# A change to a kernel

A Trainium2 kernel in raw Bass. Each change is traced through the code before it is run; then its result is given, and at the end why.

## The inputs

From the reference program:

~~~python
kernel_name = 'mk_recurrent_d2_jaxref_r8_8d0fa4'
~~~

The reference program's inputs, by name, type and shape:

~~~text
L0_attn_x: float32 [16, 256, 128]
L0_attn_Wq: float32 [128, 128]
L0_attn_Wk: float32 [128, 128]
L0_attn_Wv: float32 [128, 128]
L0_attn_Wf1: float32 [128, 16]
L0_attn_Wf2: float32 [16, 128]
L0_attn_Wbeta: float32 [128, 8]
L0_attn_Wog1: float32 [128, 16]
L0_attn_Wog2: float32 [16, 128]
L0_attn_norm_w: float32 [128]
L0_attn_Wo: float32 [128, 128]
L0_ffn_gate_w: float32 [64, 128]
L0_ffn_gate_bias: float32 [64]
L0_ffn_We_gate: float32 [64, 128, 64]
L0_ffn_We_up: float32 [64, 128, 64]
L0_ffn_We_down: float32 [64, 64, 128]
L0_ffn_Ws_gate: float32 [128, 64]
L0_ffn_Ws_up: float32 [128, 64]
L0_ffn_Ws_down: float32 [64, 128]
L1_attn_wq: float32 [128, 32]
L1_attn_bq: float32 [32]
L1_attn_wqc: float32 [32, 0]
L1_attn_bqc: float32 [0]
L1_attn_wqr: float32 [128, 128]
L1_attn_bqr: float32 [128]
L1_attn_wkv: float32 [128, 32]
L1_attn_bkv: float32 [32]
L1_attn_wkr: float32 [128, 128]
L1_attn_bkr: float32 [128]
L1_attn_wkc: float32 [32, 0]
L1_attn_bkc: float32 [0]
L1_attn_wv: float32 [32, 128]
L1_attn_bv: float32 [128]
L1_attn_wo: float32 [128, 128]
L1_attn_bo: float32 [128]
L1_ffn_gate: float32 [128, 16]
L1_ffn_W1: float32 [16, 128, 256]
L1_ffn_b1: float32 [16, 256]
L1_ffn_W2: float32 [16, 256, 128]
L1_ffn_b2: float32 [16, 128]
~~~

## The kernel

This version passes the check below. Parts that the changes do not touch are left out, as marked.

~~~python
from contextlib import ExitStack
import numpy as np
import concourse.bass as bass
from concourse import mybir
F32 = mybir.dt.float32
F32R = mybir.dt.float32r
BF16 = mybir.dt.bfloat16
ALU = mybir.AluOpType
ACT = mybir.ActivationFunctionType
AX = mybir.AxisListType
P = 128
B, N, D = 16, 256, 128
TP = 32
NT = N // TP
TOK = B * TP
NS = TOK // P
BS = P // TP
LN_EPS = 1e-5
H0, HD0 = 8, 16
# ... lines 20 to 26 left out
E0, F0, K0, G0, TG0 = 64, 64, 8, 8, 4
EG0 = E0 // G0
PAIRS = E0 // 2
ROUTE_SCALE = 2.5
NEG = -1e30
SLOTS = 3 * PAIRS + 2
STEPS = 9
H1, HD1, DC1 = 16, 8, 32
E1, F1, K1 = 16, 256, 3
class Count:
    def __init__(self, tile, per_tile):
        self.base, self.per_tile, self.n = tile * per_tile, per_tile, 0
    def next(self, k=1):
        self.n += k
# ... lines 41 to 47 stand in the diff
            return ctx.enter_context(nc.sbuf_tensor(name, shape, dt))
        ident = sb("ident", [P, P])
        onehot = sb("onehot", [P, E0])
        tri = sb("tri", [P, G0 * G0])
        bias64 = sb("bias64", [P, E0])
        eps = sb("eps", [P, 2])
        carrier = sb("carrier", [P, 1])
        wf1 = sb("wf1", [P, 2, HD0])
        wf1T = sb("wf1T", [HD0, 2, P])
        wf2 = sb("wf2", [HD0, 2, D])
        wbeta = sb("wbeta", [P, H0])
# ... lines 59 to 67 stand in the diff
        xn = sb("xn", [P, NS, D])
        stat = sb("stat", [P, 2, NS])
        xt_hi, xt_lo = ([sb(f"xt_{part}{i}", [P, TOK], F32R) for i in range(2)] for part in ("hi", "lo"))
        zs = sb("zs", [P, NS, ZW])
        biased = sb("biased", [P, NS, E0])
        top_of_group = sb("top_of_group", [P, NS * G0, 8])
        mine = sb("mine", [P, NS, G0])
        cmp_gt = sb("cmp_gt", [P, NS, G0, G0])
        masked = sb("masked", [P, NS, E0])
        top8 = sb("top8", [P, NS, 8])
        replaced = sb("replaced", [P, NS, E0])
# ... lines 79 to 88 stand in the diff
        g_out = zs[:, 1, 0:TOK].rearrange("p (s c) -> p s c", s=NS)
        zr = [sb(f"zr{i}", [P, TP, ZR]) for i in range(2)]
        prod = sb("prod", [P, TP, HD0])
        raws = sb("raws", [P, TP, 4, HD0])
        sums = sb("sums", [P, TP, 4])
        coef = sb("coef", [P, 6, TP])
        q_k = [sb(f"q_k{i}", [P, TP]) for i in range(2)]
        ynorm = sb("ynorm", [P, TP])
        products = sb("products", [P, 4, HD0, HD0])
        part = sb("part", [P, HD0, HD0])
        wp = products[:, :, :, :].rearrange("p a b c -> p (a b c)")[:, 0:ZW].rearrange("p (h c) -> p h c", h=H0)
        w3 = [sb(f"w3_{i}", [P, TP, HD0]) for i in range(2)]
        yo = sb("yo", [P, TP, HD0])
        rs = ctx.enter_context(nc.psum_tensor("rs", [P, 4, HD0, HD0], F32))
# ... lines 103 to 109 left out
        s_x = sem("x_loaded")
# ... lines 111 to 145 left out
        s_dn = sem("moe_hidden_used")
# ... lines 147 to 151 left out
        s_gst = sem("gate_stored")
# ... lines 153 to 164 left out
        s_yst = sem("y_stored")
# ... lines 166 to 174 left out
        UNITS = len(UNITS_AT)
# ... lines 176 to 184 left out
        CH = 16
# ... lines 186 to 188 left out
        def _(sp):
            xr = d["L0_attn_x"].rearrange("(s b) (t n) d -> t b n s d", b=BS, n=TP)
            def load_x(t):
                for b in range(BS):
                    src = xr[bass.ds(t, 1), b].rearrange("o n s d -> (o n) s d")
                    sp.dma_start(x_sb[TP * b:TP * (b + 1), :, :], src).then_inc(s_x, 16)
            load_x(0)
            sp.dma_start(ident[:, :], d["c_ident"]).then_inc(s_small, 16)
            sp.dma_start(onehot[:, :], d["c_onehot"]).then_inc(s_small, 16)
            sp.dma_start(tri[:, :], d["c_tri"].rearrange("(o c) -> o c", o=1).to_broadcast([P, G0 * G0])).then_inc(s_small, 16)
            sp.dma_start(bias64[:, :], d["L0_ffn_gate_bias"].rearrange("(o c) -> o c", o=1).to_broadcast([P, E0])).then_inc(s_small, 16)
# ... lines 200 to 204 left out
            for at, name in ((ZQ, "L0_attn_Wq"), (ZK, "L0_attn_Wk"), (ZV, "L0_attn_Wv")):
                sp.dma_start(wp[:, :, at:at + HD0], d[name].rearrange("i (h c) -> i h c", h=H0)).then_inc(s_small, 16)
            sp.dma_start(wbeta[:, :], d["L0_attn_Wbeta"]).then_inc(s_small, 16)
            names = ("L0_ffn_We_gate", "L0_ffn_We_up")
            def load_chunk(k):
# ... lines 210 to 212 left out
                dst = stages[k % 3]
                if w < 2:
                    src = d[names[w]][c * CH:(c + 1) * CH].rearrange("e i f -> i e f")
                    sp.dma_start(dst[:, 0:CH * F0].rearrange("p (e f) -> p e f", e=CH), src).then_inc(s_stage[k % 3], 16)
                else:
                    sp.dma_start(dst[:, 0:F0], d["L0_ffn_Ws_gate"]).then_inc(s_stage[k % 3], 16)
                    sp.dma_start(dst[:, F0:2 * F0], d["L0_ffn_Ws_up"]).then_inc(s_stage[k % 3], 16)
            for k in range(3):
                load_chunk(k)
            def pass_z(t, par, later):
                for s in range(NS):
# ... lines 224 to 226 left out
                    for b in range(BS):
                        if later and (s, b) == (0, 1):
                            sp.wait_ge(s_po, (t - 1) * POST)
                        sp.dma_start(z_dram[bass.ds(t, 1), s, b].rearrange("o h n c -> (o n) h c"),
                                     zs[TP * b:TP * (b + 1), s, :].rearrange("p (h c) -> p h c", h=H0)).then_inc(s_zst, 16)
                sp.wait_ge(s_zst, (t + 1) * (16 * NS * BS))
                sp.dma_start(zr[par][:, :, 0:ZC], z_dram[bass.ds(t, 1)].rearrange("o s b h n c -> (o s b h) n c")).then_inc(s_zld, 16)
            def store_gate(t):
                sp.wait_ge(s_g, t + 1)
                sp.dma_start(g_dram[bass.ds(t, 1)].rearrange("o s p c -> (o p) s c"), g_out).then_inc(s_gst, 16)
            def store_y(t):
                sp.wait_ge(s_yo, t + 1)
                sp.dma_start(y_dram[bass.ds(t, 1)].rearrange("o q n c -> (o q) n c"), yo[:, :, :]).then_inc(s_yst, 16)
# ... lines 240 to 242 left out
            sp.dma_start(wd[:, 0:PAIRS, :], d["L0_ffn_We_down"].rearrange("(p a) f n -> (a f) p n", a=2)).then_inc(s_wd, 16)
            sp.dma_start(wd[0:F0, PAIRS, :], d["L0_ffn_Ws_down"]).then_inc(s_wd, 16)
            sp.wait_ge(s_xc, 1)
            load_x(1)
            def tile(t, par, first, ahead, load):
# ... lines 248 to 251 left out
                if not ahead:
                    store_gate(t - 1)
                if load:
                    sp.wait_ge(s_xc, t + 2)
                    load_x(t + 2)
            tile(0, 0, True, True, True)
            with sp.Fori(0, NT // 2 - 2) as i:
                tile(i * 2 + 1, 1, False, True, True)
                tile(i * 2 + 2, 0, False, True, True)
# ... lines 261 to 268 stand in the diff
        def _(pool):
            pool.memset(eps[:, 0:1], LN_EPS).then_inc(s_eps, 1)
            pool.memset(eps[:, 1:2], RNN_EPS).then_inc(s_eps, 1)
            def products(t, par):
                q, k, f = (field(par, at) for at in (ZQ, ZK, ZF))
# ... lines 274 to 301 left out
            def gated(t, par):
                pool.wait_ge(s_yst, t * 16)
                pool.tensor_tensor(yo[:, :, :], field(par, VAL), wide(q_k[par][:, :], HD0), ALU.mult).then_inc(s_po, 1)
                pool.wait_ge(s_st, (t + 1) * (STEPS * TP))
# ... lines 306 to 314 left out
            for k, (w, c) in enumerate(chunks):
# ... lines 316 to 321 left out
                for m, (hi, lo, at, n, off) in enumerate(parts):
                    src = stages[k % 3][:, off:off + n]
                    pool.tensor_scalar(hi[:, at:at + n], src, 1.0, 1.0, ALU.mult, ALU.mult).then_inc(s_hi_tmp, 1)
                    pool.wait_ge(s_hi_tmp, k + 1 + m)
                    pool.tensor_tensor(lo[:, at:at + n], src, hi[:, at:at + n].bitcast(F32), ALU.subtract).then_inc(s_split, 1)
            def tile(t, par, first, ahead):
                for p in range(PAIRS + 1):
# ... lines 329 to 338 left out
                    if p < PAIRS:
                        if p > 0 or not first:
                            pool.wait_ge(s_h, t * (PAIRS + 1) + p)
                        pool.tensor_tensor(hid1[:, :], g, u, ALU.mult).then_inc(s_h1, 1)
                        pool.wait_ge(s_h1, t * PAIRS + (p + 1))
                        if p >= 2 or not first:
                            pool.wait_ge(s_dn, t * (PAIRS + 1) + (p - 1))
                        pool.tensor_tensor(hid[:, (p + par) % 2, :], hid1[:, :], c, ALU.mult).then_inc(s_h, 1)
                    else:
                        pool.wait_ge(s_dn, t * (PAIRS + 1) + (p - 1))
                        pool.tensor_tensor(hid[0:F0, (p + par) % 2, :], g[0:F0], u[0:F0], ALU.mult).then_inc(s_h, 1)
            tile(0, 0, True, True)
            with pool.Fori(0, NT // 2 - 1) as i:
# ... lines 352 to 357 stand in the diff
        def _(act):
            act.wait_ge(s_eps, 2)
            act.wait_ge(s_small, SMALL * 16)
            act.activation(wp[:, :, ZB], wbeta[:, :], ACT.Copy).then_inc(s_w12, 1)
            act.wait_ge(s_w1t_ps, 1)
            act.activation(wf1T[:, :, :], pb[0:HD0, 0, 0:2 * P].rearrange("p (a b) -> p a b", a=2), ACT.Copy).then_inc(s_w1t, 1)
            act.wait_ge(s_w12_ps, 1)
            for a, at in ((0, ZF), (1, ZG)):
                act.activation(wp[:, :, at:at + HD0], pb[:, 2, D * a:D * (a + 1)].rearrange("p (h c) -> p h c", h=H0),
                               ACT.Copy).then_inc(s_w12, 1)
            def norm(t):
# ... lines 369 to 371 left out
                act.activation(stat[:, 1, :], stat[:, 0, :], ACT.Sqrt, bias=eps[:, 0:1], scale=1.0 / D).then_inc(s_std, 1)
            def project(t, par, k, side):
# ... lines 374 to 379 left out
                if k == 0:
                    act.wait_ge(s_zst, t * (16 * NS * BS))
# ... lines 382 to 387 left out
            def gate_sums(t):
                act.wait_ge(s_dn, (t + 1) * (PAIRS + 1))
                act.wait_ge(s_zst, (t + 2) * (16 * NS * BS))
# ... lines 391 to 406 left out
            def key_norm(t):
                act.wait_ge(s_kk, t + 1)
                act.activation(root, sums[:, :, 0], ACT.Sqrt, bias=eps[:, 1:2]).then_inc(s_kn, 1)
            def out_norm(t):
                act.wait_ge(s_yy, t + 1)
                act.activation(ynorm[:, :], ynorm[:, :], ACT.Sqrt, bias=eps[:, 1:2], scale=1.0 / HD0).then_inc(s_yn, 1)
            def tile(t, par, first, ahead):
                if first:
                    act.wait_ge(s_split, len(chunks) + 1)
                for r in range(SLOTS):
# ... lines 417 to 426 left out
                    if ahead and what == 0 and p in UNITS_AT:
                        if p == UNITS_AT[3]:
                            act.wait_ge(s_gst, t * 16)
# ... lines 430 to 437 left out
                    if what == 0 and (p >= RING or not first):
                        act.wait_ge(s_h, t * (PAIRS + 1) + (p - RING + 1))
                    dst = (act_g, act_u, act_c)[what][0:n, p % RING, :]
                    act.activation(dst, pb[0:n, what, :], ACT.Silu if what == 0 else ACT.Copy).then_inc(s_ev, 1)
# ... lines 442 to 460 left out
        def _(pe):
# ... lines 462 to 475 left out
            def project(t, par, k, side):
                bank = pb[:, side, :]
                hi, lo = xt_hi[par], xt_lo[par]
# ... lines 479 to 504 left out
            def down(t, par, p):
# ... lines 506 to 518 left out
            def experts(t, par, first, ahead):
# ... lines 520 to 524 left out
                for p in range(PAIRS + 1):
# ... lines 526 to 542 left out
                    for what, (w_hi, w_lo) in enumerate(((wg_hi, wg_lo), (wu_hi, wu_lo))):
                        r = 3 * p + what
                        slot_free(r)
                        if p < PAIRS:
                            at = slice(2 * F0 * p, 2 * F0 * (p + 1))
                            last = split3(pb[:, what, :], w_hi[:, at], w_lo[:, at], xt_hi[par][:, :], xt_lo[par][:, :])
                        else:
                            at = slice(E0 * F0, (E0 + 1) * F0)
# ... lines 551 to 583 left out
        def _(dve):
# ... lines 585 to 625 left out
            def route(t, stage):
# ... lines 627 to 694 left out
                elif stage == 27:
                    after(57)
                    dve.tensor_copy(cws[:, :, 0:E0], chosen).then_inc(s_rt, 1)
                else:
                    after(58)
                    dve.tensor_tensor(cws[:, :, E0:2 * E0], chosen, cws[:, :, 0:E0].bitcast(F32), ALU.subtract).then_inc(s_cws, 1)
# ... lines 701 to 724 left out
            state, x1, x2 = (rs[:, j] for j in range(3))
            r, w1 = rs[:, 3, 0], rs[:, 3, 1]
# ... lines 727 to 739 left out
            def step(t, par, n, first, ahead):
                z = zr[par]
                at = t * (STEPS * TP) + STEPS * n
                two = lambda a: z[:, n, a:a + 2 * HD0].rearrange("p (j k) -> p j k", j=2).unsqueeze(2).to_broadcast([P, 2, HD0, HD0])
                row = lambda a: z[:, n:n + 1, a:a + HD0].to_broadcast([P, HD0, HD0])
# ... lines 745 to 747 left out
                dve.wait_ge(s_st, at)
                dve.tensor_tensor(products[:, 2:4], two(ZG), twice, ALU.mult).then_inc(s_st, 1)
                dve.tensor_tensor(products[:, 0:2], two(ZF), twice, ALU.mult).then_inc(s_st, 1)
                dve.wait_ge(s_st, at + 1)
                dve.tensor_reduce(rs[:, 3, 0:2], products[:, 2:4], AX.X, ALU.add).then_inc(s_st, 1)
                dve.wait_ge(s_st, at + 2)
                dve.tensor_reduce(w3[par][:, n, :], products[:, 1], AX.X, ALU.add).then_inc(s_st, 1)
                dve.wait_ge(s_st, at + 3)
                dve.tensor_tensor(r, r, z[:, n, VAL:VAL + HD0], ALU.add).then_inc(s_st, 1)
                dve.tensor_tensor(x1, row(ZA), over(w1, HD0), ALU.mult).then_inc(s_st, 1)
                dve.wait_ge(s_st, at + 5)
                dve.tensor_tensor(x2, row(ZK), over(r, HD0), ALU.mult).then_inc(s_st, 1)
                dve.wait_ge(s_st, at + 6)
                dve.tensor_tensor(part[:, :, :], products[:, 0], x1, ALU.add).then_inc(s_st, 1)
                between(t, par, n, 0, first, ahead)
                dve.wait_ge(s_st, at + 8)
                dve.tensor_tensor(state, part[:, :, :], x2, ALU.add).then_inc(s_st, 1)
# ... lines 765 to 780 left out
                coefficients(0, 0, stage)
            tile(0, 0, True, True)
            with dve.Fori(0, NT // 2 - 1) as i:
                tile(i * 2 + 1, 1, False, True)
                tile(i * 2 + 2, 0, False, True)
# ... lines 786 to 830 stand in the diff
        stat = sb("stat", [P, 5, NS])
        xt = [sb(f"xt{i}", [P, 2, TOK], F32R) for i in range(2)]
        rope = sb("rope", [P, 3, TOK])
        logits = sb("logits", [P, NS, E1])
        raw = sb("raw", [P, NS, E1])
# ... lines 836 to 839 left out
        gT = sb("gT", [P, TOK])
        HR = 4
        hid = sb("hid", [P, HR, TOK])
        acc = sb("acc", [P, NS, D])
        qb = [b[:, :].rearrange("p (h n) -> p h n", h=H1) for b in (big0, big1)]
        kr = xt[0][:, :, :].rearrange("p a n -> p (a n)"), wqk[:, :, :, :].rearrange("p a j n -> p (a j n)")
        rep = sb("rep", [P, 4, 4, P], F32R)
# ... lines 847 to 853 stand in the diff
        place = 0
        def carve(pattern, **sizes):
            nonlocal place
            n = int(np.prod(list(sizes.values())))
            place += n
            assert place <= E1 * F1
            return big2[:, place - n:place].rearrange(pattern, **sizes)
        ckv_b = carve("p (o n) -> p o n", o=1, n=N)[:, 0, :]
        VC = P // 4
        vp = [hid[:, 2 * i:2 * i + 2, :].rearrange("p k (h c) -> p k h c", h=H1) for i in range(2)]
        pt = carve("p (a n) -> p a n", a=4, n=3 * N)
        o_raw = rope[:, 0:2, :]
        rec = sb("rec", [P, 2, H1])
        o_tok = carve("p (k c) -> p k c", k=2, c=D)
        oT = carve("p (o n) -> p o n", o=1, n=N)[:, 0, :]
        x2b = xs[:, 0:2, :], xs[:, 2:4, :]
        g1b = gs[:, 0:2, :], gs[:, 2:4, :]
        prodb = ys[:, 0:2, :]
# ... lines 872 to 889 stand in the diff
        s_ln = sem("m_ln_chain")
        s_x2 = sem("m_x2_ready")
        s_x2st = sem("m_x2_stored")
        s_xc, s_sq, s_var, s_std, s_xn = (sem("m_" + n) for n in ("centred", "squared", "variance_summed", "std_ready", "normalised"))
        s_xt_ps, s_xth, s_xtl = sem("m_xT_in_psum"), sem("m_xT_hi_ready"), sem("m_xT_lo_ready")
# ... lines 895 to 944 left out
        UNITS = ["k"] * 2 + ["q_dve", "q_act"] + ["max0"] * 8 + ["max1"] * 8 + ["v", "mT"]
# ... lines 946 to 950 left out
        def read(b, i):
            if BY_ACT[i]:
                return s_ua_act, b * N_ACT + sum(BY_ACT[:i + 1])
            return s_ua_dve, b * N_DVE + (i + 1 - sum(BY_ACT[:i + 1]))
# ... lines 955 to 999 stand in the diff
                r = dst.rearrange("(s b) (t n) d -> t b n s d", b=BS, n=TP)
                for b in range(BS):
                    sp.dma_start(r[bass.ds(t, 1), b].rearrange("o n s d -> (o n) s d"), src[TP * b:TP * (b + 1)]).then_inc(signal, 16)
            def pass_x2(t, more):
                sp.wait_ge(s_x2, t + 1)
                store_tile(x2_dram, xs[:, :, :], t, s_x2st)
                if more:
                    sp.wait_ge(s_x2st, (t + 1) * (16 * BS))
                    sp.wait_ge(s_xc, t + 1)
                    load(t + 1)
            def store_gate(t):
                sp.wait_ge(s_g1, t + 1)
                store_tile(g1_dram, acc[:, :, :], t, s_g1st)
# ... lines 1013 to 1024 left out
            sp.wait_ge(s_x2st, NT * (16 * BS))
            sp.wait_ge(s_g1st, NT * 16 * BS)
# ... lines 1027 to 1032 left out
            def finish(b, par, more):
                sp.wait_ge(s_done, b + 1)
                sp.dma_start(out_dram[bass.ds(b, 1)].rearrange("o (k n) d -> n (o k) d", k=2), outb).then_inc(s_ost, 16)
                if more:
                    load_b(b + 2, par)
            with sp.Fori(0, B // 2 - 1) as i:
                for par in range(2):
                    finish(i * 2 + par, par, True)
            finish(B - 2, 0, False)
            finish(B - 1, 1, False)
# ... lines 1043 to 1052 stand in the diff
            pool.memset(ckvT[DC1:DC1 + 1, :, :], 1.0).then_inc(s_init, 1)
            pool.wait_ge(s_init, 10)
            with pool.Fori(0, NT) as t:
                at = bass.ds(t * TP, TP)
                for j, (hi, lo) in enumerate(((qh, ql), (kh, kl))):
                    pool.wait_ge(s_qkh, t * 2 + (j + 1))
                    pool.tensor_tensor(lo[:, :, at], rope[:, 2 * j, :].rearrange("p (b n) -> p b n", n=TP), hi[:, :, at].bitcast(F32), ALU.subtract).then_inc(s_qkl, 1)
            pool.wait_ge(s_w2o, NT * E1)
            pool.memset(ckv_b, 0.0).then_inc(s_init, 1)
            for i in range(2):
                pool.wait_ge(s_init, 11 + 2 * i)
                pool.memset(vp[i], 0.0).then_inc(s_init, 1)
                pool.wait_ge(s_init, 12 + 2 * i)
                pool.memset(vp[i][:, :, :, HD1:HD1 + 1], 1.0).then_inc(s_init, 1)
        @block.scalar
        def _(act):
            act.wait_ge(s_w, NW * 16)
# ... lines 1070 to 1074 left out
            act.wait_ge(s_init, 9)
            def front(t, par, stage):
# ... lines 1077 to 1082 left out
                elif stage == "sqrt":
                    act.wait_ge(s_var, t + 1)
                    act.activation(stat[:, 3, :], stat[:, 2, :], ACT.Sqrt, bias=eps[:, 0:1], scale=1.0 / D).then_inc(s_std, 1)
# ... lines 1086 to 1091 left out
            def tile(t, par, ahead):
                act.wait_ge(s_kv_ps, t + 1)
                act.wait_ge(s_w1s, 4)
                at = bass.ds(t * TP, TP)
                act.activation(ckvT[0:DC1, :, at], pb[0:DC1, 0, :].rearrange("p (b n) -> p b n", n=TP), ACT.Gelu,
                               bias=cols[0:DC1, 2 * E1 + 3:2 * E1 + 4]).then_inc(s_kv, 1)
                act.wait_ge(s_gT_ps, t + 1)
                act.activation(gT[0:E1, :], pb[0:E1, 1, :], ACT.Copy).then_inc(s_gT, 1)
                act.wait_ge(s_b2, t + 1)
                act.wait_ge(s_g1st, t * (16 * BS))
                act.activation(acc[:, :, :], pb[:, 7, :].rearrange("p (s c) -> p s c", s=NS), ACT.Copy).then_inc(s_acc0, 1)
                for r in range(2 * E1):
                    if r == 2:
                        for j in range(2):
                            act.wait_ge(s_rope_done, t * 2 + (j + 1))
                            act.activation(rope[:, 2 * j, :], rope[:, 2 * j, :], ACT.Gelu).then_inc(s_gelu, 1)
                    if r in (6, 8):
                        j = r // 2 - 3
                        act.wait_ge(s_gelu, t * 2 + (j + 1))
                        act.activation((qh, kh)[j][:, :, at], rope[:, 2 * j, :].rearrange("p (b n) -> p b n", n=TP), ACT.Copy).then_inc(s_qkh, 1)
# ... lines 1112 to 1126 left out
            def a_unit(b, par, i):
                if i == 0:
                    act.activation(ckv_b[0:DC1 + 1, :], ckvT[0:DC1 + 1, bass.ds(b, 1), :].rearrange("p o n -> p (o n)"), ACT.Copy).then_inc(s_ckb, 1)
                if not BY_ACT[i]:
                    return
                src = pb[:, i % 2, :]
                act.wait_ge(s_ua, b * NU + (i + 1))
                if UNITS[i] == "k":
                    act.activation(kr[par][:, 512 * i:512 * (i + 1)], src, ACT.Copy).then_inc(s_ua_act, 1)
# ... lines 1136 to 1145 left out
            def x_unit(b, par, u):
                act.wait_ge(s_st, b * XU + (u + 1))
                act.wait_ge(s_pv, b * (XU // 2) + max(u // 2 - 1, 0))
                at = 512 * (2 + 2 * (u % 2)) + N
# ... lines 1150 to 1177 left out
        def _(pe):
# ... lines 1179 to 1191 left out
            def front(t, par, stage):
                hi, lo = xt[par][:, 0, :], xt[par][:, 1, :]
# ... lines 1194 to 1216 left out
            def tile(t, par, ahead):
                hi, lo = xt[par][:, 0, :], xt[par][:, 1, :]
# ... lines 1219 to 1227 left out
                for e in range(E1 + 1):
                    if ahead and e in PE_AT:
                        front(t + 1, 1 - par, PE_AT[e])
                    if e < E1:
                        for a in range(2):
# ... lines 1233 to 1239 left out
                            at = slice(P * r, P * (r + 1))
# ... lines 1241 to 1263 left out
            def a_unit(b, par, i):
# ... lines 1265 to 1269 left out
                if u == "k" or u[0] == "q":
                    hi, lo, kind = (kh, kl, 2) if u == "k" else (qh, ql, 0)
# ... lines 1272 to 1323 left out
            def o_unit(b, i):
                if i == O_TB:
                    pe.wait_ge(s_raw, b + 1)
                    for g in range(4):
                        for k in range(2):
                            src = o_raw[:, g // 2, N * (g % 2) + P * k:N * (g % 2) + P * (k + 1)]
# ... lines 1330 to 1365 left out
        def _(dve):
            def over(ap, n):
                return ap.unsqueeze(len(ap.shape)).to_broadcast([*ap.shape, n])
            half = D // 2
            dve.wait_ge(s_w, NW * 16)
            dve.wait_ge(s_init, 9)
            for j in range(2):
                w, hi = wproj[:, j, :], wqk_hi[:, 2 * j, :]
                dve.tensor_copy(hi, w).then_inc(s_prep, 1)
                dve.tensor_scalar(wqk_hi[:, 2 * j + 1, 0:half], w[:, half:D], -1.0, None, ALU.mult).then_inc(s_prep, 1)
                dve.tensor_copy(wqk_hi[:, 2 * j + 1, half:D], w[:, 0:half]).then_inc(s_prep, 1)
                dve.wait_ge(s_prep, 6 * j + 3)
                whole = hi.bitcast(F32)
                dve.tensor_tensor(wqk_lo[:, 2 * j, :], w, whole, ALU.subtract).then_inc(s_prep, 1)
                dve.tensor_tensor(wqk_lo[:, 2 * j + 1, 0:half], whole[:, half:D], w[:, half:D], ALU.subtract).then_inc(s_prep, 1)
                dve.tensor_tensor(wqk_lo[:, 2 * j + 1, half:D], w[:, 0:half], whole[:, 0:half], ALU.subtract).then_inc(s_prep, 1)
# ... lines 1382 to 1388 stand in the diff
            dve.memset(mhl[:, :, :].bitcast(F32), 0.0).then_inc(s_mz, 1)
            dve.wait_ge(s_mz, 1)
            dve.wait_ge(s_cols, 2)
            def mix(t, par, stage):
                if stage == 0:
                    dve.wait_ge(s_gld, t * 16 + 16)
                    dve.wait_ge(s_x, (t + 1) * (16 * BS))
                    dve.wait_ge(s_s_ps, t + 1)
                    dve.tensor_tensor(xc[:, :, :], pb[:, 1, :].rearrange("p (s c) -> p s c", s=NS), gs[:, :, :], ALU.mult).then_inc(s_ln, 1)
                    dve.wait_ge(s_ln, t * LN + 1)
                    dve.tensor_tensor(xs[:, :, :], xs[:, :, :], xc[:, :, :], ALU.add).then_inc(s_x2, 1)
                    dve.wait_ge(s_x2, t + 1)
                    dve.tensor_reduce(stat[:, 0, :], xs[:, :, :], AX.X, ALU.add).then_inc(s_ln, 1)
# ... lines 1402 to 1404 left out
                    dve.tensor_tensor(xc[:, :, :], xs[:, :, :], over(stat[:, 1, :], D), ALU.add).then_inc(s_xc, 1)
# ... lines 1406 to 1413 left out
                else:
                    dve.wait_ge(s_xth, t + 1)
                    dve.tensor_tensor(xt[par][:, 1, :], pb[:, 0, :], xt[par][:, 0, :].bitcast(F32), ALU.subtract).then_inc(s_xtl, 1)
            def turn(t):
                dve.wait_ge(s_qkl, t * 2)
                at = bass.ds(t * TP, TP)
                for j in range(2):
                    for m, (bias, table) in enumerate(((cols[:, 2 * E1 + j:2 * E1 + j + 1], cosT), (rcols[:, j:j + 1], sinT))):
# ... lines 1422 to 1424 left out
                        dst = rope[:, (2 * j, 1)[m], :].rearrange("p (b n) -> p b n", n=TP)
# ... lines 1426 to 1429 left out
                    dve.tensor_tensor(rope[:, 2 * j, :], rope[:, 2 * j, :], rope[:, 1, :], ALU.add).then_inc(s_rope_done, 1)
            peak, total = row1[:, 0, :], row1[:, 1, :]
            def centre(t):
# ... lines 1433 to 1436 left out
                dve.tensor_tensor(logits[:, :, :], lg, over(peak, E1), ALU.subtract).then_inc(s_cen, 1)
# ... lines 1438 to 1469 left out
            def selectors(i):
                dst = (rep[:, :, :, :].rearrange("p k g r -> p (k g r)"), esel[:, :, :].rearrange("p h m -> p (h m)"))[i // 2]
                dve.wait_ge(s_rep_ld, 16 * (i + 1))
                dve.tensor_copy(dst[:, STAGED * (i % 2):STAGED * (i % 2 + 1)], rep_stage).then_inc(s_rep, 1)
            def experts(t, par, ahead):
                dve.wait_ge(s_gt, t + 1)
                dve.wait_ge(s_acc0, t + 1)
                for e in range(E1):
# ... lines 1478 to 1484 left out
                    for s in range(NS):
                        sub = slice(P * s, P * (s + 1))
# ... lines 1487 to 1491 left out
                turn(t)
                experts(t, par, ahead)
                if ahead:
                    route(t + 1, 1 - par)
            for stage in range(4):
# ... lines 1497 to 1510 stand in the diff
            tile(NT - 2, 0, True)
            tile(NT - 1, 1, False)
            def a_unit(b, par, i):
                if BY_ACT[i]:
                    return
                src, u = pb[:, i % 2, :], UNITS[i]
                dve.wait_ge(s_ua, b * NU + (i + 1))
                if u == "q_dve":
                    for g in range(2):
                        q = src[:, N * g:N * (g + 1)].unsqueeze(1).to_broadcast([P, 4, N])
                        last = dve.tensor_tensor(qb[par][:, 4 * g:4 * (g + 1), :], q, over(qmask[:, :], N), ALU.mult)
# ... lines 1522 to 1524 left out
                src = src.rearrange("p (h n) -> p h n", h=2)[:, :, 0:P * (k + 1)]
                dve.tensor_reduce(mrow[:, k, 2 * j:2 * j + 2], src, AX.X, ALU.max).then_inc(s_ua_dve, 1)
                if i == NU - 3:
# ... lines 1528 to 1530 left out
                    dve.tensor_tensor(mhl[:, :, H1:2 * H1], mrow[:, :, :], mhl[:, :, 0:H1].bitcast(F32), ALU.subtract).then_inc(s_mhl, 1)
            def o_unit(b, par, n, i):
# ... lines 1533 to 1541 left out
                if i == O_END:
                    dve.wait_ge(s_wo, b + 1)
                    dve.wait_ge(s_g1l[par], n * 16 + 16)
                    dve.tensor_tensor(prodb, pb[:, 7, 0:N].rearrange("p (k c) -> p k c", k=2), g1b[par], ALU.mult).then_inc(s_fin, 1)
# ... lines 1546 to 1560 left out
            both(None, B - 2, None, 0, B // 2 - 1)
            both(None, B - 1, None, 1, B // 2 - 1)
def build(nc, d, out):
    def scratch(name, *shape):
        return nc.dram_tensor(name, shape, F32).ap()
    z = scratch("z_scratch", NT, NS, BS, H0, TP, ZC)
    y = scratch("y_scratch", NT, P, TP, HD0)
    g0 = scratch("g0_scratch", NT, NS, P, D)
    x2 = scratch("x2_scratch", B, N, D)
    g1 = scratch("g1_scratch", B, N, D)
# ... lines 1571 to 1578 stand in the diff
        "c_ident": np.eye(P, dtype=f),
        "c_onehot": np.tile(np.eye(E0, dtype=f), (2, 1)),
        "c_tri": np.tril(np.ones((G0, G0), f), -1).reshape(-1),
        "c_rot": np.roll(np.eye(P, dtype=f), D // 2, axis=1) * np.where(np.arange(P) < D // 2, 1, -1).astype(f)[:, None],
        "c_qmask": np.repeat(np.eye(4, dtype=f), P // 4, axis=0),
        "c_mask": np.where(np.arange(P)[None, :] > np.arange(P)[:, None], f(NEG), f(0)),
    }
    freq = (1.0 / 10000.0 ** (np.arange(0, D, 2, dtype=f) / f(D))).astype(f)
    angle = np.arange(N, dtype=f)[:, None] * freq[None, :]
    angle = np.concatenate([angle, angle], -1)
    c["c_cosT"] = np.ascontiguousarray(np.cos(angle).T)
    c["c_sinT"] = np.ascontiguousarray(np.sin(angle).T)
# ... lines 1591 to 1618 left out
~~~

## The check

Each version is built for the chip and then run in the instruction-level simulator with its race detector on. The run must end, and the outputs must be finite and agree with the reference within bounds. A version can fail by a data race, a semaphore race, a deadlock, NaN or inf, wrong values, a read of memory that it has not written, or a refusal by the build. The simulator fills memory that was never written with NaN and refuses most reads of bytes that still belong to an earlier tile. The race detector takes semaphore waits and drains, with what follows from them, as order. Queue order serves between TensorE's matmuls and transposes, except in the row-tile case below; on another engine it does not order a compute instruction's write after an earlier compute instruction's read, whatever the distance. It also counts as data races, when nothing orders them, two engines on one PSUM bank and 32-partition quadrant, reads included; two matmuls from different row tiles of one tiling mode into one bank and quadrant; and two Pool instructions in which different Q7 cores both read or both write the same 16 partitions, the cores being counted from each operand's start partition. A wait on an engine's compute instruction covers its earlier compute instructions. Most reads of SBUF or PSUM bytes last written under another tensor's name are refused, padding included.

## Change 1, to the kernel above

~~~diff
--- before.py
+++ after.py
@@ -41,7 +41,48 @@
         return self.base + self.n
     def check(self):
         assert self.n == self.per_tile, (self.n, self.per_tile)
-def layer0(nc, d, scratch, sem):
+class Shared:
+    RING = 3
+    def __init__(self, nc, ctx, sem):
+        def sb(name, shape, dt=F32):
+            return ctx.enter_context(nc.sbuf_tensor("shared_" + name, shape, dt))
+        self.wg_hi, self.wg_lo = (sb(name, [P, (E0 + 1) * F0], F32R) for name in ("hi", "lo"))
+        self.wd = sb("down", [P, PAIRS + 1, D])
+        self.rings = sb("rings", [P, 3 * self.RING * TOK])
+        self.place = 0
+        self.ident, self.rot, self.wo0, self.wkv, self.b2, self.wv, self.wo, self.bo, self.mask = (self.carve(P) for _ in range(9))
+        self.rows = self.carve(P)[0:2 * E1 + 4]
+        self.cosT, self.sinT = self.carve(N), self.carve(N)
+        self.wproj = self.carve(2 * D).rearrange("p (j c) -> p j c", j=2)
+        self.xs, self.ys, self.gs = (self.carve(NS * D).rearrange("p (s c) -> p s c", s=NS) for _ in range(3))
+        self.gate, self.qmask = self.carve(E1), self.carve(4)
+        self.w1_hi, self.w1_lo = self.wg_hi[:, 0:E1 * F1], self.wg_lo[:, 0:E1 * F1]
+        self.w1 = self.wd[:, :, :].rearrange("p a n -> p (a n)")[:, 0:E1 * F1]
+        self.s_init = sem("m_constants_set")
+        self.s_w = sem("m_weights_loaded")
+        self.s_w1 = [sem(f"m_w1_loaded{i}") for i in range(4)]
+        self.s_w1h = sem("m_w1_hi_written")
+        self.s_w1s = sem("m_w1_split")
+        self.s_x = sem("m_x_loaded")
+        self.s_yld = sem("m_y_loaded")
+        self.s_gld = sem("m_gate_loaded")
+    def carve(self, n):
+        self.place += n
+        assert self.place <= 3 * self.RING * TOK
+        return self.rings[:, self.place - n:self.place]
+ZEROED = 5
+def load_tile(sp, d, scratch, area, t):
+    y_dram, g_dram = scratch
+    xr = d["L0_attn_x"].rearrange("(s b) (t n) d -> t b n s d", b=BS, n=TP)
+    for b in range(BS):
+        sp.dma_start(area.xs[TP * b:TP * (b + 1), :, :], xr[bass.ds(t, 1), b].rearrange("o n s d -> (o n) s d")).then_inc(area.s_x, 16)
+    for s in range(NS):
+        for b in range(BS):
+            src = y_dram[bass.ds(t, 1), (s * BS + b) * H0:(s * BS + b + 1) * H0]
+            sp.dma_start(area.ys[TP * b:TP * (b + 1), s, :].rearrange("p (h c) -> p h c", h=H0),
+                         src.rearrange("o h n c -> (o n) h c")).then_inc(area.s_yld, 16)
+    sp.dma_start(area.gs[:, :, :], g_dram[bass.ds(t, 1)].rearrange("o s p c -> (o p) s c")).then_inc(area.s_gld, 16)
+def layer0(nc, d, scratch, sem, area):
     z_dram, y_dram, g_dram = scratch
     with ExitStack() as ctx:
         def sb(name, shape, dt=F32):
@@ -59,9 +100,8 @@
         gate_w = sb("gate_w", [E0, D])
         wp_hi, wp_lo = sb("wp_hi", [P, ZW], F32R), sb("wp_lo", [P, ZW], F32R)
         wr_hi, wr_lo = sb("wr_hi", [P, E0], F32R), sb("wr_lo", [P, E0], F32R)
-        wg_hi, wg_lo = sb("wg_hi", [P, (E0 + 1) * F0], F32R), sb("wg_lo", [P, (E0 + 1) * F0], F32R)
+        wg_hi, wg_lo, wd = area.wg_hi, area.wg_lo, area.wd
         wu_hi, wu_lo = sb("wu_hi", [P, (E0 + 1) * F0], F32R), sb("wu_lo", [P, (E0 + 1) * F0], F32R)
-        wd = sb("wd", [P, PAIRS + 1, D])
         sel = sb("sel", [P, E0, F0], F32R)
         x_sb = sb("x_sb", [P, NS, D])
         xc = sb("xc", [P, NS, D])
@@ -79,10 +119,8 @@
         cw = sb("cw", [P, NS, E0])
         cws = sb("cws", [P, NS, 2 * E0], F32R)
         cwt = sb("cwt", [P, TOK], F32R)
-        RING = 3
-        act_g = sb("act_g", [P, RING, TOK])
-        act_u = sb("act_u", [P, RING, TOK])
-        act_c = sb("act_c", [P, RING, TOK])
+        RING = area.RING
+        act_g, act_u, act_c = (area.rings[:, RING * TOK * i:RING * TOK * (i + 1)].rearrange("p (r t) -> p r t", r=RING) for i in range(3))
         hid1 = sb("hid1", [P, TOK])
         hid = sb("hid", [P, 2, TOK])
         yt = zs[:, 0, 0:TOK]
@@ -261,8 +299,41 @@
             tile(NT - 3, 1, False, True, True)
             tile(NT - 2, 0, False, True, False)
             tile(NT - 1, 1, False, False, False)
+            store_gate(NT - 1)
+            def w(dst, src):
+                sp.dma_start(dst, src).then_inc(area.s_w, 16)
+            row = lambda name: d[name].rearrange("(o c) -> o c", o=1)
+            sp.wait_ge(s_dn, NT * (PAIRS + 1))
+            w1 = area.w1.rearrange("p (e f) -> p e f", e=E1)
+            for i in range(4):
+                at = slice(i * (E1 // 4), (i + 1) * (E1 // 4))
+                sp.dma_start(w1[:, at, :], d["L1_ffn_W1"][at].rearrange("e i f -> i e f")).then_inc(area.s_w1[i], 16)
+            w(area.ident, d["c_ident"])
+            w(area.rot, d["c_rot"])
+            w(area.qmask, d["c_qmask"])
+            w(area.mask, d["c_mask"])
+            w(area.wo0, d["L0_attn_Wo"])
+            w(area.wproj[:, 0, :], d["L1_attn_wqr"])
+            w(area.wproj[:, 1, :], d["L1_attn_wkr"])
+            w(area.gate, d["L1_ffn_gate"])
+            w(area.wo, d["L1_attn_wo"])
+            w(area.cosT, d["c_cosT"])
+            w(area.sinT, d["c_sinT"])
+            sp.wait_ge(area.s_init, ZEROED)
+            w(area.rows[0:2 * E1, :], d["L1_ffn_b1"].rearrange("e (a p) -> (e a) p", a=2))
+            w(area.rows[2 * E1:2 * E1 + 1, :], row("L1_attn_bqr"))
+            w(area.rows[2 * E1 + 1:2 * E1 + 2, :], row("L1_attn_bkr"))
+            w(area.rows[2 * E1 + 2:2 * E1 + 3, :], row("L0_attn_norm_w"))
+            w(area.rows[2 * E1 + 3:2 * E1 + 4, 0:DC1], row("L1_attn_bkv"))
+            w(area.b2[0:E1, :], d["L1_ffn_b2"])
+            w(area.wv[0:DC1, :], d["L1_attn_wv"])
+            w(area.wv[DC1:DC1 + 1, :], row("L1_attn_bv"))
+            w(area.bo[0:1, :], row("L1_attn_bo"))
+            w(area.wkv[:, 0:DC1], d["L1_attn_wkv"])
+            sp.wait_ge(s_yst, 16)
+            sp.wait_ge(s_gst, 16)
+            load_tile(sp, d, (y_dram, g_dram), area, 0)
             store_y(NT - 1)
-            store_gate(NT - 1)
             sp.wait_ge(s_yst, NT * 16)
             sp.wait_ge(s_gst, NT * 16)
         @block.gpsimd
@@ -352,6 +423,15 @@
                 tile(i * 2 + 1, 1, False, True)
                 tile(i * 2 + 2, 0, False, True)
             tile(NT - 1, 1, False, False)
+            pool.wait_ge(s_dn, NT * (PAIRS + 1))
+            for buffer in (area.rows, area.wkv, area.b2, area.wv, area.bo):
+                pool.memset(buffer, 0.0).then_inc(area.s_init, 1)
+            for i in range(4):
+                at = slice(i * (E1 * F1 // 4), (i + 1) * (E1 * F1 // 4))
+                pool.wait_ge(area.s_w1[i], 16)
+                pool.tensor_scalar(area.w1_hi[:, at], area.w1[:, at], 1.0, 1.0, ALU.mult, ALU.mult).then_inc(area.s_w1h, 1)
+                pool.wait_ge(area.s_w1h, i + 1)
+                pool.tensor_tensor(area.w1_lo[:, at], area.w1[:, at], area.w1_hi[:, at].bitcast(F32), ALU.subtract).then_inc(area.s_w1s, 1)
             gated(NT - 1, 1)
             normed(NT - 1)
         @block.scalar
@@ -786,45 +866,33 @@
             tile(NT - 1, 1, False, False)
             out_sums(NT - 1)
             out_norm(NT - 1)
-def layer1(nc, d, scratch, out_dram, sem):
+def layer1(nc, d, scratch, out_dram, sem, area):
     y_dram, g_dram, x2_dram, g1_dram = scratch
     with ExitStack() as ctx:
         def sb(name, shape, dt=F32):
             return ctx.enter_context(nc.sbuf_tensor("l1_" + name, shape, dt))
         NB = B + 1
-        ident = sb("ident", [P, P])
+        ident, rot, rows, wo0, wproj = area.ident, area.rot, area.rows, area.wo0, area.wproj
+        wkv, gate, b2, wv, wo, bo = area.wkv, area.gate, area.b2, area.wv, area.wo, area.bo
+        cosT, sinT, qmask = area.cosT, area.sinT, area.qmask
+        xs, ys, gs = area.xs, area.ys, area.gs
         ident_b, mask_b = sb("ident_b", [P, P], BF16), sb("mask_b", [P, P], BF16)
-        rot = sb("rot", [P, P])
-        rows = sb("rows", [2 * E1 + 4, P])
         cols = sb("cols", [P, 2 * E1 + 4])
         rcols = sb("rcols", [P, 2])
         eps = sb("eps", [P, 2])
         carrier = sb("carrier", [P, 1])
-        wo0 = sb("wo0", [P, D])
-        wproj = sb("wproj", [P, 2, D])
         wqk = sb("wqk", [P, 2, 4, D], F32R)
         wqk_hi, wqk_lo = wqk[:, 0], wqk[:, 1]
-        wkv = sb("wkv", [P, P])
         wkv_hi, wkv_lo = sb("wkv_hi", [P, P], F32R), sb("wkv_lo", [P, P], F32R)
-        gate = sb("gate", [P, E1])
         gate_hi, gate_lo = sb("gate_hi", [P, E1], F32R), sb("gate_lo", [P, E1], F32R)
-        b2 = sb("b2", [P, D])
-        wv = sb("wv", [P, D])
-        wo = sb("wo", [P, D])
-        bo = sb("bo", [P, D])
         ones = sb("ones", [P, P])
-        cosT, sinT = sb("cosT", [P, N]), sb("sinT", [P, N])
-        big0 = sb("big0", [P, E1 * F1], F32R)
-        big1 = sb("big1", [P, E1 * F1], F32R)
+        big0, big1 = area.w1_hi, area.w1_lo
         big2 = sb("big2", [P, E1 * F1])
         w1_hi, w1_lo = big0, big1
         w2 = big2[:, :].rearrange("p (e a n) -> p e a n", e=E1, a=2)
         qh, ql = sb("qh", [P, B, N], F32R), sb("ql", [P, B, N], F32R)
         kh, kl = sb("kh", [P, B, N], F32R), sb("kl", [P, B, N], F32R)
-        ckvT = sb("ckvT", [P, B, N])
-        xs = sb("xs", [P, NS, D])
-        ys = sb("ys", [P, NS, D])
-        gs = sb("gs", [P, NS, D])
+        ckvT = area.w1.rearrange("p (b n) -> p b n", n=N)
         yT = sb("yT", [P, TOK])
         xc = sb("xc", [P, NS, D])
         xn = sb("xn", [P, NS, D])
@@ -847,7 +915,6 @@
         STAGED = 2 * TOK
         rep_stage = rope[:, 0:2, :].rearrange("p a b -> p (a b)")
         esel = sb("esel", [P, H1, P], F32R)
-        qmask = sb("qmask", [P, 4])
         mrow = sb("mrow", [P, 2, H1])
         mhl = sb("mhl", [P, 2, P], F32R)
         mT = [sb(f"mT{i}", [P, N], F32R) for i in range(2)]
@@ -872,18 +939,11 @@
         outb = ys[:, 2:4, :]
         pb = ctx.enter_context(nc.psum_tensor("l1_pb", [P, 8, 512], F32))
         pbf = pb[:, :, :].rearrange("p a b -> p (a b)")
-        s_w = sem("m_weights_loaded")
-        s_w1 = sem("m_w1_loaded")
-        s_w1b = sem("m_w1_second_half_loaded")
+        s_w, s_init, s_w1s, s_x, s_yld, s_gld = area.s_w, area.s_init, area.s_w1s, area.s_x, area.s_yld, area.s_gld
         s_w2 = sem("m_w2_loaded")
-        s_init = sem("m_constants_set")
         s_cols_ps = sem("m_columns_in_psum")
         s_cols = sem("m_columns_ready")
         s_prep = sem("m_weights_split")
-        s_w1s = sem("m_w1_split")
-        s_x = sem("m_x_loaded")
-        s_yld = sem("m_y_loaded")
-        s_gld = sem("m_gate_loaded")
         s_yt_ps = sem("m_yT_in_psum")
         s_yt = sem("m_yT_ready")
         s_s_ps = sem("m_mixed_in_psum")
@@ -955,45 +1015,8 @@
         block = ctx.enter_context(nc.Block())
         @block.sync
         def _(sp):
-            def w(dst, src):
-                sp.dma_start(dst, src).then_inc(s_w, 16)
-            row = lambda name: d[name].rearrange("(o c) -> o c", o=1)
-            w(ident[:, :], d["c_ident"])
-            w(rot[:, :], d["c_rot"])
-            w(qmask[:, :], d["c_qmask"])
-            w(rope[:, 1, 0:P], d["c_mask"])
-            xr = d["L0_attn_x"].rearrange("(s b) (t n) d -> t b n s d", b=BS, n=TP)
             def load(t):
-                for b in range(BS):
-                    sp.dma_start(xs[TP * b:TP * (b + 1), :, :], xr[bass.ds(t, 1), b].rearrange("o n s d -> (o n) s d")).then_inc(s_x, 16)
-                for s in range(NS):
-                    for b in range(BS):
-                        src = y_dram[bass.ds(t, 1), (s * BS + b) * H0:(s * BS + b + 1) * H0]
-                        sp.dma_start(ys[TP * b:TP * (b + 1), s, :].rearrange("p (h c) -> p h c", h=H0),
-                                     src.rearrange("o h n c -> (o n) h c")).then_inc(s_yld, 16)
-                sp.dma_start(gs[:, :, :], g_dram[bass.ds(t, 1)].rearrange("o s p c -> (o p) s c")).then_inc(s_gld, 16)
-            load(0)
-            sp.wait_ge(s_init, 9)
-            w(rows[0:2 * E1, :], d["L1_ffn_b1"].rearrange("e (a p) -> (e a) p", a=2))
-            w(rows[2 * E1:2 * E1 + 1, :], row("L1_attn_bqr"))
-            w(rows[2 * E1 + 1:2 * E1 + 2, :], row("L1_attn_bkr"))
-            w(rows[2 * E1 + 2:2 * E1 + 3, :], row("L0_attn_norm_w"))
-            w(rows[2 * E1 + 3:2 * E1 + 4, 0:DC1], row("L1_attn_bkv"))
-            w(wo0[:, :], d["L0_attn_Wo"])
-            w(wproj[:, 0, :], d["L1_attn_wqr"])
-            w(wproj[:, 1, :], d["L1_attn_wkr"])
-            w(gate[:, :], d["L1_ffn_gate"])
-            w(b2[0:E1, :], d["L1_ffn_b2"])
-            w(wv[0:DC1, :], d["L1_attn_wv"])
-            w(wv[DC1:DC1 + 1, :], row("L1_attn_bv"))
-            w(wo[:, :], d["L1_attn_wo"])
-            w(bo[0:1, :], row("L1_attn_bo"))
-            w(cosT[:, :], d["c_cosT"])
-            w(sinT[:, :], d["c_sinT"])
-            w(wkv[:, 0:DC1], d["L1_attn_wkv"])
-            for half, ready in enumerate((s_w1, s_w1b)):
-                at = slice(half * (E1 // 2), (half + 1) * (E1 // 2))
-                sp.dma_start(ckvT[:, at, :], d["L1_ffn_W1"][at].rearrange("e i f -> i e f")).then_inc(ready, 16)
+                load_tile(sp, d, (y_dram, g_dram), area, t)
             for a in range(2):
                 sp.dma_start(w2[:, :, a, :], d["L1_ffn_W2"].rearrange("e (a f) n -> a f e n", a=2)[a]).then_inc(s_w2, 16)
             def store_tile(dst, src, t, signal):
@@ -1043,10 +1066,9 @@
             sp.wait_ge(s_ost, B * 16)
         @block.gpsimd
         def _(pool):
-            zeroed = rows[:, :], wkv[:, :], b2[:, :], wv[:, :], bo[:, :], ones[:, :], gT[:, :]
-            for i, (buffer, value) in enumerate((*((z, 0.0) for z in zeroed), (eps[:, 0:1], LN_EPS), (ones[0:1, :], 1.0))):
+            for i, (buffer, value) in enumerate(((ones[:, :], 0.0), (gT[:, :], 0.0), (eps[:, 0:1], LN_EPS), (ones[0:1, :], 1.0))):
                 if i:
-                    pool.wait_ge(s_init, i)
+                    pool.wait_ge(s_init, ZEROED + i)
                 pool.memset(buffer, value).then_inc(s_init, 1)
             pool.wait_ge(s_init, 9)
             pool.wait_ge(s_w1s, 4)
@@ -1382,7 +1404,7 @@
             dve.tensor_copy(wkv_hi[:, :], wkv[:, :]).then_inc(s_prep, 1)
             dve.tensor_copy(gate_hi[:, :], gate[:, :]).then_inc(s_prep, 1)
             dve.tensor_copy(ident_b[:, :], ident[:, :]).then_inc(s_prep, 1)
-            dve.tensor_copy(mask_b[:, :], rope[:, 1, 0:P]).then_inc(s_prep, 1)
+            dve.tensor_copy(mask_b[:, :], area.mask).then_inc(s_prep, 1)
             dve.wait_ge(s_prep, 16)
             dve.tensor_tensor(wkv_lo[:, :], wkv[:, :], wkv_hi[:, :].bitcast(F32), ALU.subtract).then_inc(s_prep, 1)
             dve.tensor_tensor(gate_lo[:, :], gate[:, :], gate_hi[:, :].bitcast(F32), ALU.subtract).then_inc(s_prep, 1)
@@ -1497,14 +1519,6 @@
                 mix(0, 0, stage)
             centre(0)
             route(0, 0)
-            for i, ready in enumerate((s_w1, s_w1b)):
-                dve.wait_ge(ready, 16)
-                n = E1 * F1 // 2
-                src = ckvT[:, i * (E1 // 2):(i + 1) * (E1 // 2), :].rearrange("p e f -> p (e f)")
-                at = slice(n * i, n * (i + 1))
-                dve.tensor_copy(w1_hi[:, at], src).then_inc(s_w1s, 1)
-                dve.wait_ge(s_w1s, 2 * i + 1)
-                dve.tensor_tensor(w1_lo[:, at], src, w1_hi[:, at].bitcast(F32), ALU.subtract).then_inc(s_w1s, 1)
             with dve.Fori(0, NT // 2 - 1) as i:
                 tile(i * 2, 0, True)
                 tile(i * 2 + 1, 1, True)
@@ -1571,8 +1585,9 @@
     with ExitStack() as ctx:
         def sem(name):
             return ctx.enter_context(nc.semaphore(name))
-        layer0(nc, d, (z, y, g0), sem)
-        layer1(nc, d, (y, g0, x2, g1), out, sem)
+        area = Shared(nc, ctx, sem)
+        layer0(nc, d, (z, y, g0), sem, area)
+        layer1(nc, d, (y, g0, x2, g1), out, sem, area)
 def constants():
     f = np.float32
     c = {
~~~

### Trace

1. Hunks in order.
- `Shared` adds `wg_hi`, `wg_lo`, `wd`, `rings`, views carved from `rings`, and semaphores. `load_tile` is factored out.
- layer0 takes `wg_*`, `wd` and the three activation rings from `area`.
- The SP tail stores gate NT-1 first, then loads the layer 1 weights and tile 0, then stores y NT-1.
- The Pool tail gains five memsets and the W1 split, ahead of `gated(NT - 1, 1)`.
- layer1 takes views from `area`, with `ckvT` over `wd` and `big0`/`big1` over `wg_hi`/`wg_lo`. SP loses its `s_w`, W1 and tile 0 loads, Pool loses five memsets, the mask comes from `area.mask`, and DVE loses its split.
- `build` creates `area` first.

2. Shapes. `rings` has 3*3*512 = 4608 elements. The carves are 9*128 = 1152, rows 128 (1280), cos/sin 512 (1792), wproj 256 (2048), xs/ys/gs 1536 (3584), gate and qmask 20, in all 3604. The assertion holds. W1 needs 16*256 = 4096; `wd` has 33*128 = 4224 and `wg` 65*64 = 4160. Each ring view is 1536 elements, split as 3 by 512.

3. SBUF in layer 1. The area takes (4160*2 + 4224 + 4608)*4 = 68608 bytes per partition. The printed rest:
- bf16 pair 512, cols, rcols, eps and carrier 164, wqk 4096, wkv halves 1024, gate halves 128, ones 512: 75044.
- big2 16384 and the four q/k tensors 65536: 156964.
- yT, xc, xn 6144, stat 80, xt 8192, rope 6144, logits and raw 512: 178036.
- gT 2048, hid 8192, acc 2048, rep 8192, esel 8192: 206708.
- mrow, mhl, mT 3200 and rec 128: 210036.
The Trainium skill's SBUF page gives about 208 KiB usable. That leaves about 2,800 bytes for lines 836 to 839, which are left out. The neighbouring routing tensors are [P, NS, E1] at 256 bytes each, so four lines of that kind fit, but the printed text does not prove it. Layer0's footprint keeps its size, since each tensor only moves.

4. Can the new writes hit bytes layer0 still reads? Pool and SP both wait `s_dn` at NT*33 = 264. PE raises `s_dn` for each hidden block it has consumed. That block needs Pool's `s_h`, and Pool's product reads g, u and c from the rings, which Act wrote earlier. Thus ring writes, ring reads, the `wg` reads and the `wd` reads precede count 264. A wait on an engine's compute instruction covers its earlier compute instructions. The `wg` matmuls of pair 32 feed the hidden block of pair 32, so they are earlier than its down matmul.

5. W1 path. Each quarter has its own `s_w1[i]`, and one DMA raises it by 16. Pool waits 16, writes `w1_hi[:, at]`, waits `s_w1h` at i+1 and subtracts into `w1_lo`. For i=0, i=1 and i=3 the waits are 1, 2 and 4. `s_w1s` ends at 4, once per subtraction. The old DVE code also reached 4 with two per half. Act and Pool in layer1 wait for 4, so `ckvT` overwrites W1 only after it has been read. The operands are all SBUF, which GpSimd may use, and the same instruction forms split the layer0 weights.

6. `s_init`. Five Pool memsets on disjoint bytes give 5, and SP's wait at `ZEROED` is met only when all five are in. Layer1: ones gives 6, wait 6, gT 7, wait 7, eps 8, wait 8, the ones row 9. The waits at 9, 10, 11 and upwards keep their counts. The second write to `ones` comes after the wait at 8, which covers the first.

7. `s_w` count. Old: 4 + 5 + 12 = 21. New: 11 before the zero wait, then rows 5, b2, wv twice, bo, wkv, which is 10, in all 21. `NW` is not printed but the number is the same. The partly loaded buffers (rows 35, wkv, b2, wv, bo) are zeroed before their DMAs, so no NaN remains in them.

8. Can `sp.wait_ge(s_yst, 16)` be met by mixed increments? `gated(t)` waits `s_yst` at t*16 before writing `yo`, and store t waits `s_yo` at t+1. Store 1 therefore begins after store 0 is complete, and 16 means store 0. For the gate, Act waits `s_gst` at t*16 in every ahead tile before refilling; for t=1 this is 16. Stores 6 and 7 lie far above 16. DRAM tile 0 of y and g is complete when read.

9. Does the moved work deadlock? Pool now waits `s_w1[0]` before `gated(NT - 1, 1)`. SP issues that DMA after `store_gate(NT - 1)`, which needs `s_g` at 8, and after `s_dn` 264. Pool's `s_h` contributions are all issued before its new wait, so 264 arrives. `s_g` 8 must not depend on y of tile 7. The printed `gate_sums` waits for `s_dn` and `s_zst`, neither of which needs `gated(NT - 1, 1)`. Whether Act's tail places its final gate work before `out_norm(NT - 1)`, which needs `s_yy`, is in lines 442 to 460, left out. If it stood after, the cycle Act, DVE, Pool, SP, Act would close. The store swap is needed here: with `store_y` first, SP would wait for `s_yo` 8 while Pool waited for `s_w1`.

10. `gate_sums(t)` waits `s_zst` at (t+2)*256. At t=7 that is 2304, above the 2048 that eight passes of z give. So the last tile must be treated in omitted lines. No verdict can rest on this count, and the change alters neither side of it.

11. Names and first reads in layer1. `ckvT`, `big0`, `xs`, `ident` and the rest are views of tensors kept alive by `build`'s stack, so their bytes keep one name. `area.mask` is loaded under `s_w`, and DVE waits `NW * 16` before `mask_b`. `rope[:, 1]` no longer receives the mask; `turn` and the rep loads write it before their own uses.

12. Removed waits. Layer1's SP had `wait_ge(s_init, 9)` for the zeroed rows, replaced by the 5 in layer0. DVE's `ready` waits are replaced by Pool's. `load(t + 1)` still follows `s_xc`, and tile 0 brings `s_x`, `s_yld` and `s_gld` to the same counts as before.

13. Weighing. No certain fault follows from the printed lines. The riskiest new access is W1 arriving in `wd` and its split in `wg_*` while layer0 finishes; `pool.wait_ge(s_dn, NT * (PAIRS + 1))` and its SP twin close it. What remains is first a cycle through `s_g` in Act's unseen tail, then the thin SBUF margin. The forecast is a pass.

Verdict before the run: it passes the check (chance of passing: 77 in 100).

### Result

The version passed the check. It also gave the right result on a Trainium2 chip.

## Why change 1 passed

A near version failed with a semaphore race:

~~~text
SemaphoreRace: Pool (I-1962) waits for semaphore $102 m_w1_loaded >= 16, which can be met by SP (I-484) (incremented it to 16) and also by SP (I-487) (incremented it to 64): on hardware the wait may pass after either.
~~~

From that version to this one:

~~~diff
--- before.py
+++ after.py
@@ -61,5 +61,5 @@
         self.s_init = sem("m_constants_set")
         self.s_w = sem("m_weights_loaded")
-        self.s_w1 = sem("m_w1_loaded")
+        self.s_w1 = [sem(f"m_w1_loaded{i}") for i in range(4)]
         self.s_w1h = sem("m_w1_hi_written")
         self.s_w1s = sem("m_w1_split")
@@ -308,5 +308,5 @@
             for i in range(4):
                 at = slice(i * (E1 // 4), (i + 1) * (E1 // 4))
-                sp.dma_start(w1[:, at, :], d["L1_ffn_W1"][at].rearrange("e i f -> i e f")).then_inc(area.s_w1, 16)
+                sp.dma_start(w1[:, at, :], d["L1_ffn_W1"][at].rearrange("e i f -> i e f")).then_inc(area.s_w1[i], 16)
             w(area.ident, d["c_ident"])
             w(area.rot, d["c_rot"])
@@ -429,5 +429,5 @@
             for i in range(4):
                 at = slice(i * (E1 * F1 // 4), (i + 1) * (E1 * F1 // 4))
-                pool.wait_ge(area.s_w1, 16 * (i + 1))
+                pool.wait_ge(area.s_w1[i], 16)
                 pool.tensor_scalar(area.w1_hi[:, at], area.w1[:, at], 1.0, 1.0, ALU.mult, ALU.mult).then_inc(area.s_w1h, 1)
                 pool.wait_ge(area.s_w1h, i + 1)
~~~

Most fragile place: the first `pool.wait_ge(area.s_w1[i], 16)`. SP issues four quarter loads of W1 in a row, with no wait between them. Each now raises its own semaphore, so 16 on `area.s_w1[0]` can come only from the first quarter. The same holds for the other three.

The near version raised one `area.s_w1` from all four loads and waited for `16 * (i + 1)`. The message names that semaphore: the wait for >= 16 can be met by I-484, which took it to 16, and by I-487, which took it to 64. These are likely the first and fourth loads.

The deciding rule is in the message, and the Trainium skill's DMA page gives the mechanism. Up to 16 engines finish a DMA independently. With two DMAs in flight on one semaphore, the later one's early increments can fill the count before the earlier data has landed. Pool could then split stale bytes into `w1_hi` and `w1_lo`. The near version on a chip: not run.

The kernel before the change also kept separate semaphores, `s_w1` and `s_w1b`, one per half.

The shared bytes are held back by `wait_ge(s_dn, NT * (PAIRS + 1))`, 8 * 33 = 264, on both SP and Pool. Removing it: not run.

The trace in hindsight. The forecast was right. Step 5 decided it: each quarter has its own `s_w1[i]`, raised to 16 by one DMA. It did not say what a shared semaphore would do. Step 8 asked the mixed-increment question only for `s_yst` and `s_gst`. Recounted: 3604 of 4608 elements carved, 210036 bytes in the printed tensors, 21 weight loads, `s_init` 9, `s_w1s` 4.

Steps 3, 9 and 10 leaned on left-out lines. The successful build settles the space doubt. The completed run settles the cycle through Act's tail in step 9 and the 2304 count in step 10.

To carry over. When a load is cut into pieces that are consumed one by one, check that pieces in flight together do not share a semaphore that is waited on at intermediate counts. Give each piece its own, wait only for the full total, or order each later piece's increments after the wait or after the increments that the wait counts.
